# A change to a kernel

A Trainium2 kernel in raw Bass. Each change is traced through the code before it is run; then its result is given, and at the end why.

## The inputs

From the reference program:

~~~python
kernel_name = 'mk_gnn_preln_d1_gnn_r8_ce48a6'
_drawn_inputs = setup_inputs
def setup_inputs(seed: int=0):
    np.random.seed(seed)
    _w = jnp.asarray
    def _rec_inputs():
        import jax
        import jax.numpy as jnp
        _gk = jax.random.key(seed)
        x = -0.000202 + 1 * jax.random.normal(jax.random.fold_in(_gk, 1), (12500, 128), jnp.float32)
        src = jax.random.randint(jax.random.fold_in(_gk, 2), (400000,), 0, 12500, jnp.int32)
        dst = jax.random.randint(jax.random.fold_in(_gk, 3), (400000,), 0, 12500, jnp.int32)
        _o = jnp.argsort(dst, stable=True)
        src = src[_o]
        dst = dst[_o]
        edge_attr_32 = 0.000196303 + 1.00016 * jax.random.normal(jax.random.fold_in(_gk, 11), (400000, 32), jnp.float32)
        return (x, src, dst, edge_attr_32)
    x, src, dst, edge_attr_32 = _rec_inputs()
    def _L0_gnn_setup():
        import jax, jax.numpy as jnp
        import numpy as np
        N, E = (6250, 100000)
        ND, ED, OD = (128, 32, 128)
        key = jax.random.key(seed)
        ks = jax.random.split(key, 12)
        inp = {'x': jax.random.normal(ks[0], (N, ND), dtype=jnp.float32), 'ei': jax.random.randint(ks[1], (2, E), 0, N, dtype=jnp.int64), 'ea': jax.random.normal(ks[2], (E, ED), dtype=jnp.float32), 'w1': jax.random.normal(ks[3], (2 * ND + ED, OD), dtype=jnp.float32) / np.sqrt(2 * ND + ED), 'b1': jnp.zeros((OD,), dtype=jnp.float32), 'w2': jax.random.normal(ks[4], (OD, OD), dtype=jnp.float32) / np.sqrt(OD), 'b2': jnp.zeros((OD,), dtype=jnp.float32), 'w_ih': jax.random.normal(ks[5], (OD, 3 * ND), dtype=jnp.float32) / np.sqrt(OD), 'b_ih': jnp.zeros((3 * ND,), dtype=jnp.float32), 'w_hh': jax.random.normal(ks[6], (ND, 3 * ND), dtype=jnp.float32) / np.sqrt(ND), 'b_hh': jnp.zeros((3 * ND,), dtype=jnp.float32)}
        return inp
    _L0_gnn_all = _L0_gnn_setup()
    _L0_gnn_in = {k: v for k, v in _L0_gnn_all.items() if k in ('w1', 'b1', 'w2', 'b2', 'w_ih', 'b_ih', 'w_hh', 'b_hh')}
    del _L0_gnn_all
    return {'x': x, 'src': src, 'dst': dst, 'edge_attr_32': edge_attr_32, 'L0_gnn_w1': _L0_gnn_in['w1'], 'L0_gnn_b1': _L0_gnn_in['b1'], 'L0_gnn_w2': _L0_gnn_in['w2'], 'L0_gnn_b2': _L0_gnn_in['b2'], 'L0_gnn_w_ih': _L0_gnn_in['w_ih'], 'L0_gnn_b_ih': _L0_gnn_in['b_ih'], 'L0_gnn_w_hh': _L0_gnn_in['w_hh'], 'L0_gnn_b_hh': _L0_gnn_in['b_hh']}
def setup_inputs(seed=0):
    import zlib
    import numpy as np
    out = dict(_drawn_inputs(seed))
    spreads = {'L0_gnn_b1': (0.0, 0.1),
     'L0_gnn_b2': (0.0, 0.1),
     'L0_gnn_b_ih': (0.0, 0.766),
     'L0_gnn_b_hh': (0.0, 0.8)}
    factors = {}
    for name, (base, spread) in spreads.items():
        noise = np.random.default_rng([zlib.crc32(name.encode()), seed]).standard_normal(out[name].shape)
        drawn = base * np.exp(spread * noise) if base else spread * noise
        out[name] = jnp.asarray(drawn.astype(out[name].dtype))
    for name, factor in factors.items():
        out[name] = (out[name] * factor).astype(out[name].dtype)
    return out
~~~

## The kernel

This version passes the check below. Parts that the changes do not touch are left out, as marked.

~~~python
from contextlib import ExitStack
import concourse.bass as bass
from concourse import mybir
ALU = mybir.AluOpType
ACT = mybir.ActivationFunctionType
AX = mybir.AxisListType
F32 = mybir.dt.float32
I32 = mybir.dt.int32
P = 128
EPS = 1e-05
N = 12500
NT = -(-N // P)
NPAD = NT * P
NB = 7
LOADS_AHEAD = 4
DST_PARTS = LOADS_AHEAD + 1
N_ZERO_DVE = N // 3
POOL_FROM = 2
ACT_FROM = 6
BATCHES = NT // NB
TAIL = N - (NT - 1) * P
assert BATCHES % 2 == 0 and BATCHES * NB == NT
E = 400000
T = 5
G = 5
GE = T * P
GROUPS = E // GE
CHUNKS = GROUPS // G
TILES = GROUPS * T
assert CHUNKS * G * GE == E
ED = 32
WB = P - ED
W = WB - 1
BMAX = N - W
FN = N // CHUNKS
assert FN * CHUNKS == N
LAG = 2
LN = LAG * FN
D = 128
GATES = 3 * D
ROW = D + 4
def gnn_kernel(nc, x, src_cols, dst_cols, dst_rows, src_tiles, dst_tiles, ea_t, w1, b1, w2, b2, w_ih, b_ih, w_hh, b_hh, out):
    p_rows = nc.dram_tensor("p_rows", [NPAD, D], F32, kind="Internal").ap()
    base_f_dram = nc.dram_tensor("base_f_dram", [CHUNKS, G], F32, kind="Internal").ap()
    base_i_dram = nc.dram_tensor("base_i_dram", [CHUNKS, G], I32, kind="Internal").ap()
    q_rows = nc.dram_tensor("q_rows", [NPAD, D], F32, kind="Internal").ap()
    sum_rows = nc.dram_tensor("sum_rows", [NPAD, ROW], F32, kind="Internal").ap()
    with ExitStack() as ctx:
        def sb(name, shape, dt=F32):
            return ctx.enter_context(nc.sbuf_tensor(name, shape, dt))
        def sem(name):
            return ctx.enter_context(nc.semaphore(name))
        def sems(name, n):
            return [sem(f"{name}{i}") for i in range(n)]
        acc = sb("acc", [P, NPAD])
        xt = acc[:, :].rearrange("p (n f) -> p n f", f=D)
        hT = sb("hT", [P, NPAD])
        low = sb("low", [P, NPAD])
        deg = low[0:1, :]
        SW = NB * D
# ... lines 61 to 77 left out
        at += GROUPS
        assert at <= NPAD
        dst_int = sb("dst_int", [P, GROUPS * T], I32)
        dst_rel = dst_int[:, :].bitcast(F32)
        rows = sb("rows", [P, G, T, D])
        onehot = sb("onehot", [P, G, T, WB])
        base_bc = onehot[:, :, :, :].rearrange("p g t w -> p (g t w)")[:, 0:GROUPS]
        lhs = sb("lhs", [P, G, GE])
        rhs = sb("rhs", [P, G, D])
        h_win = sb("h_win", [P, W])
        w1_dst = sb("w1_dst", [P, D])
        idx = sb("idx", [P, G, T], I32)
        count = sb("count", [WB, G])
        ident = sb("ident", [P, P])
        iota_w = sb("iota_w", [P, W])
        w2ih = sb("w2ih", [P, GATES])
        whh_sb = sb("whh_sb", [P, GATES])
        b2_col = sb("b2_col", [P, 1])
        b2ih = sb("b2ih", [1, GATES])
        bih_col = sb("bih_col", [P, 3])
        bhh_col = sb("bhh_col", [P, 3])
        brz_col = sb("brz_col", [P, 2])
        eps_col = sb("eps_col", [P, 1])
        stats = sb("stats", [P, 2, NB, 6])
        mv = sb("mv", [P, 2, NB, 2])
        std = sb("std", [P, 2, NB])
        rstd = sb("rstd", [P, 2, NB])
        table_load = sb("table_load", [P, 1])
        zero_col = sb("zero_col", [P, 1])
        shift = sb("shift", [P, 2, NB])
        gmin = sb("gmin", [P, G])
        gmax = sb("gmax", [P, G])
        base_f = sb("base_f", [P, G])
        base_n = sb("base_n", [P, G], I32)
        viol = sb("viol", [P, 4])
        floor_c = sb("floor_c", [P, 1])
        flag_f = sb("flag_f", [1, 1])
        flag_i = sb("flag_i", [1, 1], I32)
        rz = sb("rz", [P, 2, FN])
        cand = sb("cand", [P, FN])
        upd = sb("upd", [P, FN])
        x_fin = sb("x_fin", [FN, D])
        out_fin = sb("out_fin", [FN, D])
        last_rz = rows[:, 0, :, :].rearrange("p t f -> p (t f)")[:, 0:2 * LN].rearrange("p (g n) -> p g n", g=2)
        last_cand = rows[:, 0, :, :].rearrange("p t f -> p (t f)")[:, 2 * LN:3 * LN]
        last_upd = rows[:, 1, 0:2, :].rearrange("p t f -> p (t f)")[:, 0:LN]
        last_x = rows[0:FN, 1, 2:2 + LAG, :]
        last_out = rows[0:FN, 2, 0:LAG, :]
        g_src, g_dst, g_out_idx = (idx[:, 0, k:k + 1] for k in range(3))
        g_p, g_q = rows[:, 0, 0, :], rows[:, 0, 1, :]
        g_sum, g_new = (rows[:, k, 0:2, :].rearrange("p t f -> p (t f)")[:, 0:ROW] for k in (1, 2))
        g_bc, g_eq, g_dup = (rows[:, 3, k, :] for k in range(3))
        g_earlier = rows[:, 4, 0, :]
        g_zero = rows[:, 4, 1:3, :].rearrange("p t f -> p (t f)")[:, 0:ROW]
        g_b1, g_one = rhs[0:1, 0, :], lhs[0:1, 0, 0:P]
        g_cols = sb("g_cols", [P, 4])
        g_dstf, g_count, g_isdup, g_outf = (g_cols[:, k:k + 1] for k in range(4))
        ps = ctx.enter_context(nc.psum_tensor("ps", [P, 4096], F32))
        onehotT_ps = ps[0:WB, 0:GE]
        pre_ps = [ps[:, 1024 + k * 1024:1024 + k * 1024 + GE] for k in range(2)]
        seg_ps = ps[:, 3072:3072 + 2 * W]
        g_dst_ps = ps[:, 0:P]
        gate_ps = ps[:, 3584:3584 + 4 * FN].rearrange("p (g n) -> p g n", g=4)
        back_ps = ps[0:FN, 3584:3584 + D]
        gate_ps1 = ps[0:1, 3584:3584 + P]
        q_ps = ps[0:W, GE:GE + D]
        last_ps = [ps[:, b * 512:b * 512 + LN] for b in (0, 1, 2, 4)]
        last_back = ps[0:FN, 3584:3584 + LAG * D].rearrange("p (k f) -> p k f", k=LAG)
        xT_ps = [ps[:, k * 1024:k * 1024 + NB * D] for k in range(2)]
        p_ps = [ps[:, 2048 + k * 1024:2048 + k * 1024 + NB * D] for k in range(2)]
        setup_ps = ps[:, 0:512]
        violT_ps = ps[0:1, 4096 - P:4096 - P + CHUNKS]
        w1_in, weights_in, bias_in, dst_in, dstn_in = (sem(n) for n in ("w1_in", "weights_in", "bias_in", "dst_in", "dstn_in"))
        ident_zeroed, consts_ready, ranges_ready, viol_ready, violT_ready, flag_ready = (sem(n) for n in (
            "ident_zeroed", "consts_ready", "ranges_ready", "viol_ready", "violT_ready", "flag_ready"))
        base_stored, base_bc_in, base_i_in, eps_set, dve_chain = (sem(n) for n in ("base_stored", "base_bc_in", "base_i_in", "eps_set", "dve_chain"))
        w2T_ready, w2T_copied, w2ih_ready, w2ih_copied = (sem(n) for n in ("w2T_ready", "w2T_copied", "w2ih_ready", "w2ih_copied"))
        pad_zeroed, x_tail_in = sem("pad_zeroed"), sem("x_tail_in")
        x_in = sems("x_in", 2)
        stats_done, aggr_done, std_ready, rstd_done, shift_ready = (sems(n, 2) for n in (
            "stats_done", "aggr_done", "std_ready", "rstd_done", "shift_ready"))
        scaled, xn_dve_ready, xn_pool_ready, xn_act_ready, xT_ready, hT_ready, hT_kept = (sems(n, 2) for n in (
            "scaled", "xn_dve_ready", "xn_pool_ready", "xn_act_ready", "xT_ready", "hT_ready", "hT_kept"))
        p_ready, p_copied, p_stored = (sems(n, 2) for n in ("p_ready", "p_copied", "p_stored"))
        dst_rel_ready, ones_set, acc_zeroed, deg_zeroed = (sem(n) for n in ("dst_rel_ready", "ones_set", "acc_zeroed", "deg_zeroed"))
        idx_in, ea_in, rows_in, h_win_ready = (sems(n, G) for n in ("idx_in", "ea_in", "rows_in", "h_win_ready"))
        onehot_ready, onehotT_ready, lhs_ready, pre_ready = (sems(n, G) for n in ("onehot_ready", "onehotT_ready", "lhs_ready", "pre_ready"))
        summed, message_ready, seg_ready, acc_added = (sems(n, G) for n in ("summed", "message_ready", "seg_ready", "acc_added"))
        gates_ready, rz_ready, n_pre_ready, cand_ready, upd_ready, back_ready, out_ready, x_fin_in, stored = (sem(n) for n in (
            "gates_ready", "rz_ready", "n_pre_ready", "cand_ready", "upd_ready", "back_ready", "out_ready", "x_fin_in", "stored"))
        fin_chain = sem("fin_chain")
        g_zeroed, g_mask_set, g_scattered, g_chain, g_b1_in = (sem(n) for n in ("g_zeroed", "g_mask_set", "g_scattered", "g_chain", "g_b1_in"))
        g_h_ready, g_q_ready, g_q_copied, g_q_stored = (sem(n) for n in ("g_h_ready", "g_q_ready", "g_q_copied", "g_q_stored"))
        g_src_in, g_dst_in, g_ea_in = (sem(n) for n in ("g_src_in", "g_dst_in", "g_ea_in"))
        g_gathered = sems("g_gathered", 3)
        g_bc_ready, g_bcT_ready, g_pre_ready, g_summed, g_message_ready, g_seg_ready, g_new_ready = (sem(n) for n in (
            "g_bc_ready", "g_bcT_ready", "g_pre_ready", "g_summed", "g_message_ready", "g_seg_ready", "g_new_ready"))
        g_sums_in, g_sumsT_ready, g_sumsT_kept = (sem(n) for n in ("g_sums_in", "g_sumsT_ready", "g_sumsT_kept"))
        block = ctx.enter_context(nc.Block())
        def wait(eng, s, value):
            if not (isinstance(value, int) and value <= 0):
                eng.wait_ge(s, value)
        def before(c, s, back):
            c2, s2 = (c, s - back) if s >= back else (c - 1, s - back + G)
            return None if isinstance(c, int) and c2 < 0 else (c2, s2)
        def over_chunks(eng, body, first=0):
            for c in range(first, LAG + 2):
                body(c)
            with eng.Fori(LAG + 2, CHUNKS) as c:
                body(c)
        def finishing(c):
            known = isinstance(c, int)
            return (c - LAG if not known or c >= LAG else None, c - LAG - 1 if not known or c > LAG else None)
        def over_fin(eng, body):
            body(0)
            with eng.Fori(1, CHUNKS) as n:
                body(n)
        def choose(eng, fast, general):
            eng.wait_ge(flag_ready, 1)
            misfit = eng.value_load(flag_i[0:1, 0:1], min_val=0, max_val=1)
            with eng.If(misfit == 0):
                fast()
            with eng.Else():
                general()
        @block.sync
        def _(sp):
            def load_x(k, par):
                xv = x[0:(NT - 1) * P, :].rearrange("(n p) f -> p n f", p=P)
                sp.dma_start(xt[:, bass.ds(k * NB, NB), :], xv[:, bass.ds(k * NB, NB), :]).then_inc(x_in[par], 16)
            pv = p_rows.rearrange("(n p) f -> p n f", p=P)
            def store(i, par):
                sp.wait_ge(p_copied[par], i + 1)
                sp.dma_start(pv[:, bass.ds((i * 2 + par) * NB, NB), :], stage[par]).then_inc(p_stored[par], 16)
            def load_next(i, par):
                sp.wait_ge(x_in[par], i * 16)
                load_x(i * 2 + par, par)
            load_x(0, 0)
            load_x(1, 1)
# ... lines 216 to 220 left out
            sp.dma_start(xt[0:TAIL, NT - 1, :], x[(NT - 1) * P:N, :]).then_inc(x_tail_in, 16)
            sp.dma_start(rhs[WB:P, :, :], w1[2 * D:2 * D + ED, :].unsqueeze(1).to_broadcast([ED, G, D])).then_inc(weights_in, 16)
            sp.dma_start(rhs[W:WB, :, :], b1.unsqueeze(0).unsqueeze(0).to_broadcast([1, G, D])).then_inc(weights_in, 16)
            sp.dma_start(w1_dst[:], w1[D:2 * D, :]).then_inc(weights_in, 16)
            sp.dma_start(w2_sb, w2).then_inc(weights_in, 16)
            sp.dma_start(wih_sb, w_ih).then_inc(weights_in, 16)
            sp.dma_start(whh_sb[:], w_hh).then_inc(weights_in, 16)
            sp.dma_start(dst_nat, dst_rows).then_inc(dstn_in, 16)
            turns = BATCHES // 2 - LOADS_AHEAD
            with sp.Fori(0, turns - 1) as i:
                for par in range(2):
# ... lines 232 to 235 left out
            store(i, 0)
            k = BATCHES - 1
            sp.wait_ge(x_in[1], k // 2 * 16)
            xv = x[0:(NT - 1) * P, :].rearrange("(n p) f -> p n f", p=P)
            sp.dma_start(xt[:, k * NB:NT - 1, :], xv[:, k * NB:NT - 1, :]).then_inc(x_in[1], 16)
            store(i, 1)
            def load_indices(c, s):
                wait(sp, rows_in[s], c * (16 * T))
                sp.dma_start(idx[:, s, :], src_cols[bass.ds(c * (G * P) + s * P, P), :]).then_inc(idx_in[s], 16)
            for s in range(G):
                load_indices(0, s)
            part = GROUPS * T // DST_PARTS
            assert part * DST_PARTS == GROUPS * T
            def load_dst(k):
                sp.dma_start(dst_int[:, bass.ds(k * part, part)], dst_cols[:, bass.ds(k * part, part)]).then_inc(dst_in, 16)
            load_dst(0)
            with sp.Fori(turns, BATCHES // 2) as i:
                for par in range(2):
                    store(i, par)
                load_dst(i - (turns - 1))
            def load_group(c, s):
                if not (isinstance(c, int) and c == 0):
                    load_indices(c, s)
                wait(sp, pre_ready[s], c)
                sp.dma_start(lhs[WB:P, s, :], ea_t[:, bass.ds(c * (G * GE) + s * GE, GE)]).then_inc(ea_in[s], 16)
            def chunk(c):
                for s in range(G):
                    load_group(c, s)
                if isinstance(c, int) and c == 0:
                    sp.wait_ge(acc_zeroed, 2)
                    for par in range(2):
                        sp.wait_ge(p_stored[par], BATCHES // 2 * 16)
                        sp.wait_ge(hT_kept[par], BATCHES // 2)
                    sp.dma_start(deg[0:1, 0:N], acc[0:1, 0:N]).then_inc(deg_zeroed, 16)
            def general():
                for s in range(G):
                    sp.wait_ge(rows_in[s], 16 * T)
                sp.dma_start(g_b1, b1.unsqueeze(0)).then_inc(g_b1_in, 16)
                with sp.Fori(0, NT) as j:
                    sp.wait_ge(g_q_copied, j + 1)
                    sp.dma_start(q_rows[bass.ds(j * P, P), :], g_q).then_inc(g_q_stored, 16)
                with sp.Fori(0, TILES) as t:
                    sp.wait_ge(g_scattered, t * 16 + 16)
                    sp.dma_start(g_src, src_tiles[bass.ds(t, 1), :].rearrange("o p -> p o")).then_inc(g_src_in, 16)
                    sp.dma_start(g_dst, dst_tiles[bass.ds(t, 1), :].rearrange("o p -> p o")).then_inc(g_dst_in, 16)
                    sp.dma_start(lhs[WB:P, 0, 0:P], ea_t[:, bass.ds(t * P, P)]).then_inc(g_ea_in, 16)
                sp.wait_ge(g_scattered, TILES * 16 + 16)
                def load_sums(j):
                    wait(sp, g_sumsT_ready, j)
                    sp.dma_start(g_sum, sum_rows[bass.ds(j * P, P), :]).then_inc(g_sums_in, 16)
                load_sums(0)
                with sp.Fori(1, NT) as j:
                    load_sums(j)
            choose(sp, lambda: over_chunks(sp, chunk), general)
        @block.gpsimd
        def _(pool):
            nc.gpsimd.memset(ident[:], 0.0).then_inc(ident_zeroed, 1)
            nc.gpsimd.memset(xt[:, NT - 1, :], 0.0).then_inc(pad_zeroed, 1)
            nc.gpsimd.memset(zero_col[:], 0.0)
            nc.gpsimd.iota(iota_w[:], [[1, W]], base=0, channel_multiplier=0, allow_small_or_imprecise_dtypes=True)
            nc.gpsimd.iota(floor_c[:], [[1, 1]], base=-FN, channel_multiplier=FN, allow_small_or_imprecise_dtypes=True)
            pool.wait_ge(ident_zeroed, 1)
            nc.gpsimd.affine_select(out=ident[:], in_=ident[:], compare_op=ALU.not_equal, fill=1.0, base=0,
                                    pattern=[[-1, P]], channel_multiplier=1).then_inc(consts_ready, 1)
            def normalise(i, par, first):
                pool.wait_ge(shift_ready[par], i + 1)
                if not first:
                    pool.wait_ge(xT_ready[par], i)
                k = ACT_FROM - POOL_FROM
                xr = acc[:, bass.ds((i * 2 + par) * (NB * D) + POOL_FROM * D, k * D)].rearrange("p (n f) -> p n f", f=D)
                y = xn[par][:, POOL_FROM * D:ACT_FROM * D].rearrange("p (n f) -> p n f", f=D)
                scale, offset = (v[:, par, POOL_FROM:ACT_FROM].unsqueeze(2).to_broadcast([P, k, D]) for v in (rstd, shift))
                nc.gpsimd.tensor_tensor(y, xr, scale, ALU.mult).then_inc(scaled[par], 1)
                pool.wait_ge(scaled[par], i + 1)
                nc.gpsimd.tensor_tensor(y, y, offset, ALU.add).then_inc(xn_pool_ready[par], 1)
            for par in range(2):
                normalise(0, par, True)
            with pool.Fori(1, BATCHES // 2) as i:
                for par in range(2):
                    normalise(i, par, False)
            for par in range(2):
                pool.wait_ge(p_stored[par], BATCHES // 2 * 16)
            arrived_reg = pool.alloc_register("indices_arrived")
            def chunk(c):
                arrived = c * 16 + 16
                if not isinstance(c, int):
                    pool.reg_add(arrived_reg, c * 16, 16)
                    arrived = arrived_reg
                for s in range(G):
                    pool.wait_ge(p_stored[1], BATCHES // 2 * 16)
                    pool.wait_ge(idx_in[s], arrived)
                    wait(pool, seg_ready[s], c)
                    for t in range(T):
                        pool.indirect_dma_start(
                            out=rows[:, s, t, :], out_offset=None, in_=p_rows[:, :],
                            in_offset=bass.IndirectOffsetOnAxis(ap=idx[:, s, t:t + 1], axis=0)).then_inc(rows_in[s], 16)
            chunk(0)
            def general():
                for s in range(G):
                    pool.wait_ge(rows_in[s], 16 * T)
                nc.gpsimd.memset(g_zero, 0.0).then_inc(g_zeroed, 1)
                nc.gpsimd.memset(g_one, 1.0).then_inc(g_zeroed, 1)
                nc.gpsimd.memset(g_earlier, 1.0).then_inc(g_zeroed, 1)
                pool.wait_ge(g_zeroed, 3)
                nc.gpsimd.affine_select(out=g_earlier, in_=g_earlier, compare_op=ALU.is_gt, fill=0.0, base=0,
                                        pattern=[[-1, P]], channel_multiplier=1).then_inc(g_mask_set, 1)
                pool.wait_ge(g_q_stored, NT * 16)
                pool.dma_start(sum_rows.rearrange("(n p) f -> p n f", p=P),
                               g_zero.unsqueeze(1).to_broadcast([P, NT, ROW])).then_inc(g_scattered, 16)
                arrived = pool.alloc_register("tile_arrived")
                with pool.Fori(0, TILES) as t:
                    pool.reg_add(arrived, t * 16, 16)
                    pool.wait_ge(p_stored[1], BATCHES // 2 * 16)
                    pool.wait_ge(g_src_in, arrived)
                    pool.wait_ge(g_dst_in, arrived)
                    pool.wait_ge(g_scattered, arrived)
                    for gathered, (buffer, table, index) in zip(g_gathered, ((g_p, p_rows, g_src), (g_q, q_rows, g_dst), (g_sum, sum_rows, g_dst))):
                        pool.indirect_dma_start(out=buffer, out_offset=None, in_=table[:, :],
                                                in_offset=bass.IndirectOffsetOnAxis(ap=index, axis=0)).then_inc(gathered, 16)
                    pool.reg_add(arrived, t, 1)
                    pool.wait_ge(flag_ready, 1)
                    pool.wait_ge(g_new_ready, arrived)
                    pool.indirect_dma_start(out=sum_rows[:, :], out_offset=bass.IndirectOffsetOnAxis(ap=g_out_idx, axis=0),
                                            in_=g_new, in_offset=None, bounds_check=NPAD - 1,
                                            oob_is_err=False).then_inc(g_scattered, 16)
            choose(pool, lambda: over_chunks(pool, chunk, 1), general)
        @block.scalar
        def _(act):
            act.dma_start(b2_col[:], b2.unsqueeze(1)).then_inc(bias_in, 16)
            act.dma_start(bih_col[:], b_ih).then_inc(bias_in, 16)
            act.dma_start(bhh_col[:], b_hh).then_inc(bias_in, 16)
            act.wait_ge(eps_set, 1)
            nc.scalar.activation(table_load[:], eps_col[:], ACT.Sqrt)
            def deviation(i, par):
                act.wait_ge(aggr_done[par], i + 1)
                nc.scalar.activation(std[:, par, :], mv[:, par, :, 1], ACT.Sqrt, bias=eps_col[:]).then_inc(std_ready[par], 1)
            def normalise(i, par, first):
                act.wait_ge(shift_ready[par], i + 1)
                if not first:
                    act.wait_ge(xT_ready[par], i)
                for t in range(ACT_FROM, NB):
                    last = nc.scalar.activation(xn[par][:, t * D:(t + 1) * D],
                                                acc[:, bass.ds((i * 2 + par) * (NB * D) + t * D, D)], ACT.Identity,
                                                bias=shift[:, par, t:t + 1], scale=rstd[:, par, t:t + 1])
                last.then_inc(xn_act_ready[par], 1)
            def relu_tiles(i, par, first):
                act.wait_ge(xT_ready[par], i + 1)
                if not first:
                    act.wait_ge(p_ready[par], i)
                nc.scalar.activation(hT_batch[par], xT_ps[par], ACT.Relu).then_inc(hT_ready[par], 1)
                nc.scalar.activation(hT[:, bass.ds((i * 2 + par) * (NB * D), NB * D)], xT_ps[par], ACT.Relu).then_inc(hT_kept[par], 1)
            def copy_products(i, par, first):
                act.wait_ge(p_ready[par], i + 1)
                if not first:
                    act.wait_ge(p_stored[par], i * 16)
                nc.scalar.copy(stage[par].rearrange("p n f -> p (n f)"), p_ps[par]).then_inc(p_copied[par], 1)
            def turn(i, first):
                deviation(i, 1)
                normalise(i, 0, False)
                relu_tiles(i - 1, 1, first)
                copy_products(i - 1, 0, first)
                deviation(i + 1, 0)
                normalise(i, 1, False)
                relu_tiles(i, 0, False)
                copy_products(i - 1, 1, first)
# ... lines 401 to 406 left out
            turn(1, True)
            with act.Fori(2, BATCHES // 2 - 1) as i:
                turn(i, False)
            i = BATCHES // 2 - 1
            deviation(i, 1)
            normalise(i, 0, False)
# ... lines 413 to 426 left out
            act.wait_ge(ranges_ready, 1)
            act.dma_start(base_f_dram, base_f[0:CHUNKS, :]).then_inc(base_stored, 16)
            act.dma_start(base_i_dram, base_n[0:CHUNKS, :]).then_inc(base_stored, 16)
            act.wait_ge(base_stored, 32)
            act.dma_start(base_i, base_i_dram.rearrange("(o c) g -> o (c g)", o=1)).then_inc(base_i_in, 16)
            act.dma_start(base_bc, base_f_dram.rearrange("(o c) g -> o (c g)", o=1).to_broadcast([P, GROUPS])).then_inc(base_bc_in, 16)
            act.wait_ge(consts_ready, 1)
            nc.scalar.copy(acc[:, N_ZERO_DVE:N], zero_col[:].to_broadcast([P, N - N_ZERO_DVE])).then_inc(acc_zeroed, 1)
            act.wait_ge(base_i_in, 16)
            for par in range(2):
                act.wait_ge(hT_kept[par], BATCHES // 2)
            def copy_window(c, s):
                b = act.value_load(base_i[0:1, bass.ds(c * G + s, 1)], min_val=0, max_val=BMAX)
                old = before(c, s, 1)
                if old:
                    act.wait_ge(onehotT_ready[old[1]], old[0] + 1)
                nc.scalar.copy(h_win[:], hT[:, bass.ds(b, W)]).then_inc(h_win_ready[s], 1)
            def copy_onehot(c, s):
                act.wait_ge(onehotT_ready[s], c + 1)
                wait(act, pre_ready[s], c)
                nc.scalar.activation(lhs[0:WB, s, :], onehotT_ps, ACT.Copy, accum_out=count[:, s:s + 1])
                nc.scalar.copy(rhs[0:W, s, :], q_ps).then_inc(lhs_ready[s], 1)
            def relu_message(c, s):
                act.wait_ge(summed[s], c + 1)
                m = rows[:, s, :, :]
                nc.scalar.activation(m, m, ACT.Relu).then_inc(message_ready[s], 1)
            def load_x_fin(n):
                wait(act, out_ready, n)
                act.dma_start(x_fin[:], x[bass.ds(n * FN, FN), :]).then_inc(x_fin_in, 16)
            def gate_activations(n):
                act.wait_ge(gates_ready, n + 1)
                wait(act, upd_ready, n)
                for g in range(2):
                    last = nc.scalar.activation(rz[:, g, :], gate_ps[:, g, :], ACT.Sigmoid, bias=brz_col[:, g:g + 1])
                last.then_inc(rz_ready, 1)
            def candidate(n):
                act.wait_ge(n_pre_ready, n + 1)
                nc.scalar.activation(cand[:], cand[:], ACT.Tanh, bias=bih_col[:, 2:3]).then_inc(cand_ready, 1)
            def store(n):
                act.wait_ge(out_ready, n + 1)
                act.dma_start(out[bass.ds(n * FN, FN), :], out_fin[:]).then_inc(stored, 16)
            def chunk(c):
                n, ending = finishing(c)
                for s in range(G):
                    if s == 0:
                        copy_window(c, 0)
                    copy_onehot(c, s)
                    if s + 1 < G:
                        copy_window(c, s + 1)
                    old = before(c, s, 2)
                    if old:
                        relu_message(*old)
                    if s == 1 and ending is not None:
                        store(ending)
                    if s == 2 and n is not None:
                        load_x_fin(n)
                    if s == 3 and n is not None:
                        gate_activations(n)
                    if s == 4 and n is not None:
                        candidate(n)
            def fin(n):
                load_x_fin(n)
                gate_activations(n)
                candidate(n)
                store(n)
            def finish_last():
                n = CHUNKS - LAG
                act.wait_ge(seg_ready[1], CHUNKS)
                act.dma_start(last_x, x[N - LN:N, :].rearrange("(k p) f -> p k f", p=FN)).then_inc(x_fin_in, 16)
                for g in range(2):
                    act.wait_ge(gates_ready, n + 1 + g)
                    nc.scalar.activation(last_rz[:, g, :], last_ps[g], ACT.Sigmoid, bias=brz_col[:, g:g + 1]).then_inc(rz_ready, 1)
                act.wait_ge(n_pre_ready, n + 1)
                nc.scalar.activation(last_cand, last_cand, ACT.Tanh, bias=bih_col[:, 2:3]).then_inc(cand_ready, 1)
                act.wait_ge(out_ready, n + 1)
                act.dma_start(out[N - LN:N, :].rearrange("(k p) f -> p k f", p=FN), last_out).then_inc(stored, 16)
                act.wait_ge(stored, (n + 1) * 16)
            def fast():
                over_chunks(act, chunk)
                for back in (2, 1):
                    relu_message(CHUNKS - 1, G - back)
                store(CHUNKS - LAG - 1)
                finish_last()
            def general():
                for s in range(G):
                    act.wait_ge(rows_in[s], 16 * T)
                def q_tile(j):
                    wait(act, g_q_ready, j)
                    nc.scalar.copy(g_bc, hT[:, bass.ds(j * P, P)]).then_inc(g_h_ready, 1)
                    wait(act, g_q_stored, j * 16)
                    act.wait_ge(g_q_ready, j + 1)
                    nc.scalar.copy(g_q, seg_ps[:, 0:D]).then_inc(g_q_copied, 1)
                q_tile(0)
                with act.Fori(1, NT) as j:
                    q_tile(j)
                with act.Fori(0, TILES) as t:
                    act.wait_ge(g_summed, t + 1)
                    nc.scalar.activation(g_p, g_p, ACT.Relu).then_inc(g_message_ready, 1)
                with act.Fori(0, NT) as j:
                    act.wait_ge(g_sumsT_ready, j + 1)
                    nc.scalar.copy(acc[:, bass.ds(j * P, P)], seg_ps[:, 0:P])
                    nc.scalar.copy(deg[0:1, bass.ds(j * P, P)], gate_ps1[0:1, 0:P]).then_inc(g_sumsT_kept, 1)
                over_fin(act, fin)
                act.wait_ge(stored, CHUNKS * 16)
            choose(act, fast, general)
        @block.vector
        def _(dve):
            chain = [0]
            def link(ins):
                chain[0] += 1
                ins.then_inc(dve_chain, 1)
                dve.wait_ge(dve_chain, chain[0])
            nc.vector.memset(eps_col[:], EPS).then_inc(eps_set, 1)
            turn_reg = dve.alloc_register("turn")
            def statistics(i, par, first):
# ... lines 542 to 548 left out
                last.then_inc(stats_done[par], 1)
                dve.wait_ge(eps_set, 1)
                dve.wait_ge(stats_done[par], turn)
                for t in range(NB):
                    last = nc.vector.bn_aggr(mv[:, par, t, :], stats[:, par, t, :])
                last.then_inc(aggr_done[par], 1)
            def scales(i, par, first):
                if not first:
                    dve.wait_ge(xn_pool_ready[par], i)
                dve.wait_ge(std_ready[par], i + 1)
                nc.vector.reciprocal(rstd[:, par, :], std[:, par, :]).then_inc(rstd_done[par], 1)
                dve.wait_ge(rstd_done[par], i + 1)
                nc.vector.scalar_tensor_tensor(out=shift[:, par, :], in0=mv[:, par, :, 0], scalar=-1.0, in1=rstd[:, par, :],
                                               op0=ALU.mult, op1=ALU.mult).then_inc(shift_ready[par], 1)
            def normalise(i, par, first):
                if not first:
                    dve.wait_ge(xT_ready[par], i)
                for t in range(POOL_FROM):
                    last = nc.vector.tensor_scalar(xn[par][:, t * D:(t + 1) * D],
                                                   acc[:, bass.ds((i * 2 + par) * (NB * D) + t * D, D)],
                                                   mv[:, par, t, 0:1], rstd[:, par, t:t + 1], ALU.subtract, ALU.mult)
                last.then_inc(xn_dve_ready[par], 1)
            statistics(0, 0, True)
            scales(0, 0, True)
            statistics(0, 1, True)
            normalise(0, 0, True)
            scales(0, 1, True)
            statistics(1, 0, False)
            normalise(0, 1, True)
            scales(1, 0, False)
            with dve.Fori(1, BATCHES // 2 - 1) as i:
                statistics(i, 1, False)
                normalise(i, 0, False)
                scales(i, 1, False)
                statistics(i + 1, 0, False)
                normalise(i, 1, False)
                scales(i + 1, 0, False)
            i = BATCHES // 2 - 1
            dve.wait_ge(x_tail_in, 16)
            statistics(i, 1, False)
            normalise(i, 0, False)
            scales(i, 1, False)
            normalise(i, 1, False)
            dve.wait_ge(dstn_in, 16)
            dn = dst_nat.rearrange("c (g e) -> c g e", g=G)
            nc.vector.tensor_reduce(gmin[0:CHUNKS, :], dn, AX.X, ALU.min)
            link(nc.vector.tensor_reduce(gmax[0:CHUNKS, :], dn, AX.X, ALU.max))
            link(nc.vector.tensor_scalar(base_f[0:CHUNKS, :], gmin[0:CHUNKS, :], float(BMAX), None, ALU.min))
            nc.vector.tensor_copy(base_n[0:CHUNKS, :], base_f[0:CHUNKS, :]).then_inc(ranges_ready, 1)
            link(nc.vector.tensor_tensor(gmax[0:CHUNKS, :], gmax[0:CHUNKS, :], base_f[0:CHUNKS, :], ALU.subtract))
            nc.vector.tensor_reduce(viol[0:CHUNKS, 0:1], gmax[0:CHUNKS, :], AX.X, ALU.max)
            link(nc.vector.tensor_reduce(viol[0:CHUNKS, 1:2], gmin[0:CHUNKS, :], AX.X, ALU.min))
            nc.vector.tensor_scalar(viol[0:CHUNKS, 0:1], viol[0:CHUNKS, 0:1], float(W - 1), None, ALU.subtract)
            dve.wait_ge(consts_ready, 1)
            link(nc.vector.tensor_tensor(viol[0:CHUNKS, 1:2], floor_c[0:CHUNKS, :], viol[0:CHUNKS, 1:2], ALU.subtract))
            nc.vector.tensor_tensor(viol[0:CHUNKS, 2:3], viol[0:CHUNKS, 0:1], viol[0:CHUNKS, 1:2], ALU.max).then_inc(viol_ready, 1)
            for par in range(2):
                dve.wait_ge(xT_ready[par], BATCHES // 2)
            nc.vector.memset(acc[:, 0:N_ZERO_DVE], 0.0).then_inc(acc_zeroed, 1)
            dve.wait_ge(bias_in, 48)
            nc.vector.tensor_tensor(brz_col[:], bih_col[:, 0:2], bhh_col[:, 0:2], ALU.add)
            dve.wait_ge(base_bc_in, 16)
            dve.wait_ge(base_i_in, 16)
            dve.wait_ge(dst_in, 16 * DST_PARTS)
            dr = dst_rel.rearrange("p (g t) -> p g t", t=T)
            nc.vector.tensor_tensor(dr, dst_int[:, :].rearrange("p (g t) -> p g t", t=T),
                                    base_bc.unsqueeze(2).to_broadcast([P, GROUPS, T]), ALU.subtract).then_inc(dst_rel_ready, 1)
            dve.wait_ge(dst_rel_ready, 1)
            nc.vector.memset(onehot[:, :, :, W:WB], 1.0).then_inc(ones_set, 1)
            dve.wait_ge(ones_set, 1)
            def build_onehot(c, s):
                wait(dve, seg_ready[s], c)
                d = dst_rel[:, bass.ds(c * (G * T) + s * T, T)]
                nc.vector.tensor_tensor(onehot[:, s, :, 0:W], iota_w[:, :].unsqueeze(1).to_broadcast([P, T, W]),
                                        d.unsqueeze(2).to_broadcast([P, T, W]), ALU.is_equal).then_inc(onehot_ready[s], 1)
            def add_pre(c, s):
                dve.wait_ge(pre_ready[s], c + 1)
                dve.wait_ge(rows_in[s], c * (16 * T) + 16 * T)
                r = rows[:, s, :, :].rearrange("p t f -> p (t f)")
                nc.vector.tensor_tensor(r, r, pre_ps[s % 2], ALU.add).then_inc(summed[s], 1)
            def add_segments(c, s, prev):
                b = dve.value_load(base_i[0:1, bass.ds(c * G + s, 1)], min_val=0, max_val=BMAX)
                dve.wait_ge(seg_ready[s], c + 1)
                if prev:
                    dve.wait_ge(acc_added[prev[1]], prev[0] * 2 + 2)
                sg = seg_ps
                nc.vector.tensor_tensor(acc[:, bass.ds(b, W)], acc[:, bass.ds(b, W)], sg[:, 0:W], ALU.add).then_inc(acc_added[s], 1)
                nc.vector.tensor_tensor(deg[0:1, bass.ds(b, W)], deg[0:1, bass.ds(b, W)], sg[0:1, W:2 * W],
                                        ALU.add).then_inc(acc_added[s], 1)
            def candidate_pre(n):
                dve.wait_ge(rz_ready, n + 1)
                nc.vector.scalar_tensor_tensor(out=upd[:], in0=gate_ps[:, 3, :], scalar=bhh_col[:, 2:3], in1=rz[:, 0, :],
                                               op0=ALU.add, op1=ALU.mult).then_inc(fin_chain, 1)
                dve.wait_ge(fin_chain, n * 3 + 1)
                nc.vector.tensor_tensor(cand[:], upd[:], gate_ps[:, 2, :], ALU.add).then_inc(n_pre_ready, 1)
            def update(n):
                dve.wait_ge(cand_ready, n + 1)
                h = hT[:, bass.ds(n * FN, FN)]
                nc.vector.tensor_tensor(upd[:], h, cand[:], ALU.subtract).then_inc(fin_chain, 1)
                dve.wait_ge(fin_chain, n * 3 + 2)
                nc.vector.tensor_tensor(upd[:], upd[:], rz[:, 1, :], ALU.mult).then_inc(fin_chain, 1)
                dve.wait_ge(fin_chain, n * 3 + 3)
                nc.vector.tensor_tensor(upd[:], upd[:], cand[:], ALU.add).then_inc(upd_ready, 1)
            def residual(n):
                dve.wait_ge(back_ready, n + 1)
                dve.wait_ge(x_fin_in, n * 16 + 16)
                wait(dve, stored, n * 16)
                nc.vector.tensor_tensor(out_fin[:], x_fin[:], back_ps, ALU.add).then_inc(out_ready, 1)
            def chunk(c):
                n, ending = finishing(c)
                for s in range(G):
                    build_onehot(c, s)
                    old = before(c, s, 2)
                    if old:
                        add_pre(*old)
                    old = before(c, s, 3)
                    if old:
                        if isinstance(c, int) and c == 0 and s == 3:
                            dve.wait_ge(deg_zeroed, 16)
                        add_segments(*old, before(c, s, 4))
                    if s == 0 and ending is not None:
                        residual(ending)
                    if s == 3 and n is not None:
                        candidate_pre(n)
                    if s == 4 and n is not None:
                        update(n)
            def fin(n):
                candidate_pre(n)
                update(n)
                residual(n)
            def finish_last():
                n = CHUNKS - LAG
                dve.wait_ge(rz_ready, n + 1)
                nc.vector.scalar_tensor_tensor(out=last_upd, in0=last_ps[3], scalar=bhh_col[:, 2:3], in1=last_rz[:, 0, :],
                                               op0=ALU.add, op1=ALU.mult).then_inc(fin_chain, 1)
                dve.wait_ge(fin_chain, n * 3 + 1)
# ... lines 685 to 695 left out
            def fast():
                over_chunks(dve, chunk)
                residual(CHUNKS - LAG - 1)
                c = CHUNKS - 1
                add_pre(c, G - 2)
                add_segments(c, G - 3, (c, G - 4))
                add_pre(c, G - 1)
                add_segments(c, G - 2, (c, G - 3))
                add_segments(c, G - 1, (c, G - 2))
                finish_last()
            def general():
                dve.wait_ge(g_mask_set, 1)
                dve.wait_ge(g_q_stored, NT * 16)
                nc.vector.memset(g_new, 0.0)
                with dve.Fori(0, TILES) as t:
                    step = [0]
                    steps = 8
                    def then(ins):
                        step[0] += 1
                        ins.then_inc(g_chain, 1)
                        dve.wait_ge(g_chain, t * steps + step[0])
                    dve.wait_ge(g_dst_in, t * 16 + 16)
                    then(nc.vector.tensor_copy(g_dstf, g_dst))
                    nc.vector.tensor_copy(g_bc, g_dstf.to_broadcast([P, P])).then_inc(g_bc_ready, 1)
                    dve.wait_ge(g_bcT_ready, t + 1)
                    then(nc.vector.tensor_scalar(g_eq, g_dst_ps, g_dstf, None, ALU.is_equal))
                    then(nc.vector.tensor_reduce(g_count, g_eq, AX.X, ALU.add))
                    then(nc.vector.tensor_tensor(g_dup, g_eq, g_earlier, ALU.mult))
                    then(nc.vector.tensor_reduce(g_isdup, g_dup, AX.X, ALU.max))
                    then(nc.vector.scalar_tensor_tensor(out=g_outf, in0=g_isdup, scalar=float(2 * NPAD), in1=g_dstf,
                                                        op0=ALU.mult, op1=ALU.add))
                    then(nc.vector.tensor_copy(g_out_idx, g_outf))
                    dve.wait_ge(g_pre_ready, t + 1)
                    for gathered in g_gathered:
                        dve.wait_ge(gathered, t * 16 + 16)
                    then(nc.vector.tensor_tensor(g_p, g_p, pre_ps[0][:, 0:D], ALU.add))
                    assert step[0] == steps
                    nc.vector.tensor_tensor(g_p, g_p, g_q, ALU.add).then_inc(g_summed, 1)
                    nc.vector.tensor_tensor(g_new[:, D:D + 1], g_sum[:, D:D + 1], g_count, ALU.add)
                    dve.wait_ge(g_seg_ready, t + 1)
                    nc.vector.tensor_tensor(g_new[:, 0:D], g_sum[:, 0:D], seg_ps[:, 0:D], ALU.add).then_inc(g_new_ready, 1)
                over_fin(dve, fin)
            dve.wait_ge(violT_ready, 1)
            link(nc.vector.tensor_reduce(flag_f[:], violT_ps, AX.X, ALU.max))
            nc.vector.tensor_scalar(flag_i[:], flag_f[:], 0.0, None, ALU.is_gt).then_inc(flag_ready, 1)
            choose(dve, fast, general)
        @block.tensor
        def _(pe):
            pe.wait_ge(consts_ready, 1)
            pe.wait_ge(w1_in, 16)
            def transpose_rows(i, par, first):
                pe.wait_ge(xn_dve_ready[par], i + 1)
                pe.wait_ge(xn_pool_ready[par], i + 1)
                pe.wait_ge(xn_act_ready[par], i + 1)
                if not first:
                    pe.wait_ge(hT_kept[par], i)
                for t in range(NB):
                    last = nc.tensor.transpose(xT_ps[par][:, t * D:(t + 1) * D], xn[par][:, t * D:(t + 1) * D], ident[:])
                last.then_inc(xT_ready[par], 1)
            def products(i, par, first):
                pe.wait_ge(hT_ready[par], i + 1)
                if not first:
                    pe.wait_ge(p_copied[par], i)
                for t in range(NB):
                    last = nc.tensor.matmul(p_ps[par][:, t * D:(t + 1) * D], hT_batch[par][:, t * D:(t + 1) * D], w1_src,
                                            start=True, stop=True)
                last.then_inc(p_ready[par], 1)
# ... lines 763 to 766 left out
            products(0, 1, True)
            with pe.Fori(1, BATCHES // 2 - 1) as i:
                transpose_rows(i, 1, False)
                products(i, 0, False)
                transpose_rows(i + 1, 0, False)
                products(i, 1, False)
            i = BATCHES // 2 - 1
            transpose_rows(i, 1, False)
            products(i, 0, False)
            products(i, 1, False)
            for par in range(2):
                pe.wait_ge(hT_kept[par], BATCHES // 2)
                pe.wait_ge(p_copied[par], BATCHES // 2)
            pe.wait_ge(weights_in, 16 * 6)
            nc.tensor.transpose(setup_ps[:, 0:D], w2_sb, ident[:]).then_inc(w2T_ready, 1)
# ... lines 782 to 787 left out
            pe.wait_ge(viol_ready, 1)
            nc.tensor.transpose(violT_ps, viol[0:CHUNKS, 2:3], ident[0:CHUNKS, 0:CHUNKS]).then_inc(violT_ready, 1)
            def transpose_onehot(c, s):
                pe.wait_ge(onehot_ready[s], c + 1)
                old = before(c, s, 1)
                if old:
                    pe.wait_ge(lhs_ready[old[1]], old[0] + 1)
                for t in range(T):
                    nc.tensor.transpose(onehotT_ps[:, t * P:(t + 1) * P], onehot[:, s, t, :], ident[:])
                pe.wait_ge(h_win_ready[s], c + 1)
                nc.tensor.matmul(q_ps, h_win[:], w1_dst[:], start=True, stop=True).then_inc(onehotT_ready[s], 1)
            def pre_activation(c, s):
                old = before(c, s, {0: 1, 1: 3}.get(s, 2))
                if old:
                    pe.wait_ge(summed[old[1]], old[0] + 1)
                pe.wait_ge(lhs_ready[s], c + 1)
                pe.wait_ge(ea_in[s], c * 16 + 16)
                for t in range(T):
                    last = nc.tensor.matmul(pre_ps[s % 2][:, t * D:(t + 1) * D], lhs[:, s, t * P:(t + 1) * P],
                                            rhs[:, s, :], start=True, stop=True)
                last.then_inc(pre_ready[s], 1)
            def segment_sums(c, s):
                pe.wait_ge(message_ready[s], c + 1)
                old = before(c, s, 1)
                if old:
                    pe.wait_ge(acc_added[old[1]], old[0] * 2 + 2)
                sg = seg_ps
                for t in range(T):
                    nc.tensor.matmul(sg[:, 0:W], rows[:, s, t, :], onehot[:, s, t, 0:W], start=(t == 0), stop=(t == T - 1))
                nc.tensor.transpose(sg[0:1, W:2 * W], count[0:W, s:s + 1], ident[0:W, 0:W]).then_inc(seg_ready[s], 1)
            def gates(n):
                if not (isinstance(n, int) and n == 0):
                    wait(pe, out_ready, n)
                a, d, h = (v[:, bass.ds(n * FN, FN)] for v in (acc, deg, hT))
                for g in range(3):
                    cols = slice(g * D, (g + 1) * D)
                    nc.tensor.matmul(gate_ps[:, g, :], w2ih[:, cols], a, start=True, stop=False)
                    last = nc.tensor.matmul(gate_ps[:, g, :], b2ih[0:1, cols], d, start=False, stop=(g == 2))
                    if g < 2:
                        nc.tensor.matmul(gate_ps[:, g, :], whh_sb[:, cols], h, start=False, stop=True)
                nc.tensor.matmul(gate_ps[:, 3, :], whh_sb[:, 2 * D:3 * D], h, start=True, stop=True).then_inc(gates_ready, 1)
            def back(n):
                pe.wait_ge(upd_ready, n + 1)
                nc.tensor.transpose(back_ps, upd[:], ident[:]).then_inc(back_ready, 1)
            def chunk(c):
                n, ending = finishing(c)
                for s in range(G):
                    transpose_onehot(c, s)
                    old = before(c, s, 1)
                    if old:
                        pre_activation(*old)
                    old = before(c, s, 2)
                    if old:
                        segment_sums(*old)
                    if s == 0 and ending is not None:
                        back(ending)
                    if s == 2 and n is not None:
                        pe.wait_ge(acc_added[G - 1], c * 2)
                        gates(n)
            def fin(n):
                gates(n)
                back(n)
            def fast():
# ... lines 851 to 873 left out
                for k in range(LAG):
                    last = nc.tensor.transpose(last_back[:, k, :], last_upd[:, k * FN:(k + 1) * FN], ident[:])
                last.then_inc(back_ready, 1)
            def general():
                pe.wait_ge(g_zeroed, 3)
                pe.wait_ge(g_b1_in, 16)
                def q_tile(j):
                    pe.wait_ge(g_h_ready, j + 1)
                    wait(pe, g_q_copied, j)
                    nc.tensor.matmul(seg_ps[:, 0:D], g_bc, w1_dst[:], start=True, stop=False)
                    nc.tensor.matmul(seg_ps[:, 0:D], g_one, g_b1, start=False, stop=True).then_inc(g_q_ready, 1)
                q_tile(0)
                with pe.Fori(1, NT) as j:
                    q_tile(j)
                with pe.Fori(0, TILES) as t:
                    pe.wait_ge(g_bc_ready, t + 1)
                    nc.tensor.transpose(g_dst_ps, g_bc, ident[:]).then_inc(g_bcT_ready, 1)
                    pe.wait_ge(g_ea_in, t * 16 + 16)
                    nc.tensor.matmul(pre_ps[0][:, 0:D], lhs[WB:P, 0, 0:P], rhs[WB:P, 0, :], start=True,
                                     stop=True).then_inc(g_pre_ready, 1)
                    pe.wait_ge(g_message_ready, t + 1)
                    nc.tensor.matmul(seg_ps[:, 0:D], g_eq, g_p, start=True, stop=True).then_inc(g_seg_ready, 1)
                def transpose_sums(j):
                    pe.wait_ge(g_sums_in, j * 16 + 16)
                    wait(pe, g_sumsT_kept, j)
                    nc.tensor.transpose(seg_ps[:, 0:P], g_sum[:, 0:D], ident[:])
                    nc.tensor.transpose(gate_ps1, g_sum[:, D:D + 1], ident[:]).then_inc(g_sumsT_ready, 1)
                transpose_sums(0)
                with pe.Fori(1, NT) as j:
                    transpose_sums(j)
                pe.wait_ge(g_sumsT_kept, NT)
                over_fin(pe, fin)
            choose(pe, fast, general)
_OUTS = [((N, D), "float32")]
def kernel(**inputs):
# ... lines 909 to 929 left out
    for name, a in laid.items():
        arrays[f"in_{name}_dram"] = a
        args.append(nc.dram_tensor(f"in_{name}_dram", a.shape, _mybir.dt.from_np(a.dtype), kind="ExternalInput").ap())
    for i, (shape, dtype) in enumerate(_OUTS):
        dt = _mybir.dt.from_np(_np.dtype(dtype))
        args.append(nc.dram_tensor(f"out_{i}_dram", shape, dt, kind="ExternalOutput").ap())
# ... lines 936 to 939 left out
~~~

## The check

Each version is built for the chip and then run in the instruction-level simulator with its race detector on. The run must end, and the outputs must be finite and agree with the reference within bounds. A version can fail by a data race, a semaphore race, a deadlock, NaN or inf, wrong values, a read of memory that it has not written, or a refusal by the build. The simulator fills memory that was never written with NaN and refuses most reads of bytes that still belong to an earlier tile.

## Change 1, to the kernel above

~~~diff
--- before.py
+++ after.py
@@ -146,11 +146,12 @@
         xT_ps = [ps[:, k * 1024:k * 1024 + NB * D] for k in range(2)]
         p_ps = [ps[:, 2048 + k * 1024:2048 + k * 1024 + NB * D] for k in range(2)]
         setup_ps = ps[:, 0:512]
-        violT_ps = ps[0:1, 4096 - P:4096 - P + CHUNKS]
+        violT_ps = ps[0:1, 3072 - P:3072 - P + CHUNKS]
+        iota_ps = ps[:, 3584 + 4 * FN:3584 + 4 * FN + W]
         w1_in, weights_in, bias_in, dst_in, dstn_in = (sem(n) for n in ("w1_in", "weights_in", "bias_in", "dst_in", "dstn_in"))
         ident_zeroed, consts_ready, ranges_ready, viol_ready, violT_ready, flag_ready = (sem(n) for n in (
             "ident_zeroed", "consts_ready", "ranges_ready", "viol_ready", "violT_ready", "flag_ready"))
-        base_stored, base_bc_in, base_i_in, eps_set, dve_chain = (sem(n) for n in ("base_stored", "base_bc_in", "base_i_in", "eps_set", "dve_chain"))
+        iota_kept, base_stored, base_bc_in, base_i_in, eps_set, dve_chain = (sem(n) for n in ("iota_kept", "base_stored", "base_bc_in", "base_i_in", "eps_set", "dve_chain"))
         w2T_ready, w2T_copied, w2ih_ready, w2ih_copied = (sem(n) for n in ("w2T_ready", "w2T_copied", "w2ih_ready", "w2ih_copied"))
         pad_zeroed, x_tail_in = sem("pad_zeroed"), sem("x_tail_in")
         x_in = sems("x_in", 2)
@@ -615,11 +616,16 @@
                                     base_bc.unsqueeze(2).to_broadcast([P, GROUPS, T]), ALU.subtract).then_inc(dst_rel_ready, 1)
             dve.wait_ge(dst_rel_ready, 1)
             nc.vector.memset(onehot[:, :, :, W:WB], 1.0).then_inc(ones_set, 1)
+            for par in range(2):
+                dve.wait_ge(p_copied[par], BATCHES // 2)
+            dve.wait_ge(consts_ready, 1)
+            nc.vector.tensor_copy(iota_ps, iota_w[:]).then_inc(iota_kept, 1)
             dve.wait_ge(ones_set, 1)
+            dve.wait_ge(iota_kept, 1)
             def build_onehot(c, s):
                 wait(dve, seg_ready[s], c)
                 d = dst_rel[:, bass.ds(c * (G * T) + s * T, T)]
-                nc.vector.tensor_tensor(onehot[:, s, :, 0:W], iota_w[:, :].unsqueeze(1).to_broadcast([P, T, W]),
+                nc.vector.tensor_tensor(onehot[:, s, :, 0:W], iota_ps.unsqueeze(1).to_broadcast([P, T, W]),
                                         d.unsqueeze(2).to_broadcast([P, T, W]), ALU.is_equal).then_inc(onehot_ready[s], 1)
             def add_pre(c, s):
                 dve.wait_ge(pre_ready[s], c + 1)
~~~

### Trace

1. The diff, in order.
   - `violT_ps` moves from columns 3968.. to 2944:3069.
   - `iota_ps` is new, at `3584 + 4 * FN`.
   - Semaphore `iota_kept` is new.
   - DVE gains waits on `p_copied` and `consts_ready`, a `tensor_copy` into `iota_ps`, and a wait on `iota_kept`.
   - `build_onehot` reads `iota_ps` in place of `iota_w`.

2. Sizes. E=400000 and GE=640 give GROUPS=625 and CHUNKS=125, so FN=100; W=95. A bank holds 512 fp32 columns. `iota_ps` is 3984:4079, which is in bank 7 (3584:4096). `gate_ps` is 3584:3984 and `back_ps` is 3584:3712, both also in bank 7. `last_back` is 3584:3840, bank 7 too. The columns of `iota_ps` are disjoint from all of them.

3. `violT_ps` at 2944:3069 is in bank 5. Does it meet `p_ps[0]`, 2048:2944? The columns end exactly where it starts. PE waits `p_copied[par]` for both parities before its transpose, so the ACT reads of bank 5 are over. DVE waits `violT_ready`, and `flag_ready` follows the linked reduce, so `pre_ps[1]` (2048:2688) is written only after that read. This move is ordered.

4. Is the seeding of `iota_ps` sound? `p_ps[1]` is 3072:3968 and touches bank 7. DVE waits `p_copied[par] >= BATCHES // 2`, so the last ACT copy has finished, and that copy itself waited for the last product. `iota_w` comes from a pool iota issued ahead of the `affine_select` that raises `consts_ready`, which DVE waits for. The output is fp32, 4 bytes, legal for VectorE into PSUM. `iota_kept` reaches 1 before the first build. PE and ACT reach their fast-path bank 7 work only after chunk 2 begins.

5. Operands of `build_onehot`: one PSUM tensor input (`iota_ps`) and one SBUF input (`d`), SBUF output. The Trainium skill's PSUM page allows at most one PSUM tensor input on VectorE, so it is legal. One further semaphore brings the printed total to roughly 155, under the 256 on the core, of which some are reserved.

6. Do later matmuls damage the values? `gates` uses `start=True` in bank 7. That clears written-bits across the bank but not data, and DVE reads return the stored data. Columns 3984:4079 keep 0..94.

7. Can DVE read bank 7 while PE writes it? The PSUM page says two engines on one bank and quadrant at once collide even at disjoint columns. `iota_ps` spans all 128 partitions, so every quadrant is shared. For chunks 0 and 1, `finishing(c)` gives None and there are no gates.

8. Chunk 2, first gates, n=0. PE at s=2 runs `transpose_onehot(2,2)`, `pre_activation(2,1)`, `segment_sums(2,0)`, then waits `acc_added[4] >= 4`, then writes `gate_ps`. DVE at s=2 ends with `add_segments(1,4)`, which lifts `acc_added[4]` to 4. Its next instruction is `build_onehot(2,3)`, waiting `seg_ready[3] >= 2`, met by `segment_sums(1,3)` at PE's (2,0).

9. Does anything make gates wait for that build? The PE waits at s=2 before gates are `onehot_ready[2]`, `lhs_ready[1]`, `h_win_ready[2]`, `summed`, `ea_in[1]`, `message_ready[0]` and `acc_added[4]`. All are satisfied by DVE instructions before `build_onehot(2,3)`. `onehot_ready[3]` is awaited only at PE's s=3, after gates. Conversely the build waits nothing from gates. The pair is unordered.

10. `build_onehot(2,4)` follows `candidate_pre(0)`, which waits `rz_ready`, so gates and the ACT reads of gates 0 and 1 are before it. That pair closes.

11. `back(ending)` at chunk 3, s=0: PE waits `upd_ready >= 1`, raised by DVE's `update(0)` at (2,4). DVE then proceeds to `build_onehot(3,0)`, waiting `seg_ready[0] >= 3`, already given at PE's (2,2). PE's `back` writes `back_ps` in bank 7 with no wait on that build: `transpose_onehot(3,0)` does wait `onehot_ready[0] >= 4` and precedes `back` on PE, so this one closes. The build of (3,1) comes after `residual`, hence after `back_ready`.

12. A middle trip, c=60: gates(58) waits `acc_added[4] >= 120`, and `build_onehot(60,3)` again stands right behind the DVE instruction that supplies it. The last, c=124, is the same. The tail (`fast`, `finish_last`) is partly left out.

13. ACT in bank 7: `gate_activations` reads `gate_ps` after `gates_ready`, and `build_onehot(c,3)` is not ordered against that either, except that DVE's own later `add_segments(c,0)` waits only `seg_ready[0]`. It is a second unordered pair on the bank.

14. Seeding, values, legality and semaphores hold. The fault met first is PE's `gates(0)` writing bank 7 against DVE's `build_onehot(2,3)` reading it, with no semaphore between; actual overlap depends on timing, but the lack of order holds on every schedule. The forecast is a PSUM bank conflict.

Verdict before the run: it fails with a data race (chance of passing: 14 in 100).

### Result

The version failed with a data race.

~~~text
PsumBankConflict: PSUM bank conflict (core 0): PE WRITE(ps) and the earlier DVE READ(ps) both use PSUM bank 7, partitions 0-31, and nothing orders them: the earlier instruction is DVE instruction #315 and engine PE is only synchronized with DVE instructions through #314.
Prior Instruction I-2449 : DVE TensorTensor wait:S[seg_ready3]>=2 out=[dt.float32@onehot_set+1440:[[2400, 128], [96, 5], [1, 95]]] in=[dt.float32@ps_set+3984:[[4096, 128], [0, 5], [1, 95]], dt.float32@dst_int_set+65:[[3125, 128], [1, 5], [0, 95]]] op=AluOpType.is_equal  update:S[onehot_ready3]++1
Current Instruction I-3539 :  PE Matmult wait:S[acc_added4]>=4 out=[dt.float32@ps_set+3584:[[4096, 128], [1, 100]]] in=[dt.float32@acc_set:[[12544, 128], [1, 100]], dt.float32@w2ih_set:[[384, 128], [1, 128]]] start_tensor_calc=True stop_tensor_calc=False tile_size=(128, 128) tile_position=(0, 0) 
~~~

## Trying a fix

Step 9 found it: the Matmult behind `acc_added4`>=4 is `gates(0)` in bank 7, and DVE #315 is `build_onehot(2, 3)`, read at ps+3984, one past #314. `gates` needs a wait for that build, and the build's own `onehot_ready[3]` supplies it.

~~~diff
--- before.py
+++ after.py
@@ -850,4 +850,5 @@
                     if s == 2 and n is not None:
                         pe.wait_ge(acc_added[G - 1], c * 2)
+                        pe.wait_ge(onehot_ready[3], c + 1)
                         gates(n)
             def fin(n):
~~~

`gates(n)` now follows `build_onehot(c, 3)`, and `build_onehot(c, 4)` already follows `rz_ready`. ACT's gate reads follow `copy_onehot(c, 3)`, hence the same build. The build waits only `seg_ready[3]` >= c, given at PE's s=0, so no deadlock appears; its next increment follows `candidate_pre(n)`, so the count is safe. What remains is the left-out tail, where `last_back` likely waits for the final update, and the simulator's handling of seeded PSUM after a start. Chance of passing: 88 in 100.

The patched version passed the check.

The run passed: with `build_onehot(c, 3)` ordered before `gates(n)`, both may use bank 7, and the seeded values survived `start=True` there; the patched version was not run on a chip. The wait cures the missing order and keeps `iota_ps`. It gives up the freedom of PE's `gates(n)` to run beside `build_onehot(c, 3)`. The tail, of which the forecast guessed at left-out lines, raised no conflict. No printed place needs the same mending.

## Why change 1 failed

The rule is the one of the Trainium skill's PSUM page: accesses by two engines to one bank and quadrant need an order between them, even at disjoint columns. Before the change `build_onehot` read `iota_w` from SBUF and touched no PSUM, so it needed no order against `gates`.

A chip would be exposed as well: the DVE instruction whose increment releases the PE write stands right before the DVE read, whose own wait is already met, and the PSUM page measures overlapping pairs as `PSUM_COLLISION`, with mostly wrong data for the reader. Whether they overlap there was not run.

The trace in hindsight. The forecast was right. Steps 8 and 9 decided it, and the message names exactly their pair.

Step 13 is false: "`build_onehot(c,3)` is not ordered against that either". ACT runs `copy_onehot(c, 3)` first, which waits `onehotT_ready[3]` at c + 1; PE raises that after waiting `onehot_ready[3]` at c + 1. So the build precedes `gate_activations`, with or without the patch. Step 13's "waits only `seg_ready[0]`" is also false: `add_segments(c, 0)` waits `acc_added[4]` too.

Step 9's "All are satisfied by DVE instructions" is inexact: ACT raises `lhs_ready[1]`, `h_win_ready[2]` and `message_ready[0]`, and SP's DMA raises `ea_in[1]`; the missing order stands.

Step 12 leaves the tail open. The printed part of DVE's `fast` calls no `build_onehot` after `over_chunks`, and the patched version ran through the tail without a conflict.

To carry over. When an SBUF constant read by a vector instruction moves into spare columns of a PSUM bank, check each such read against every other engine's access to that bank and quadrant, starting with the instruction right behind the increment that releases the other engine.
